# Routing count and rank ordering on the Vector engine, and the coverage of the early late-adds on GpSimd

A Trainium2 kernel in raw Bass, reviewed for correctness before it was run.

## The reference

~~~python
import numpy as np
import jax
import jax.numpy as jnp
def _softmax(x, axis=-1):
    return jax.nn.softmax(x, axis=axis)
def _gelu(x):
    return jax.nn.gelu(x, approximate=True)
def _silu(x):
    return jax.nn.silu(x)
def _sigmoid(x):
    return jax.nn.sigmoid(x)
def _layernorm(x, axis=-1, eps=1e-05):
    m = jnp.mean(x, axis=axis, keepdims=True)
    v = jnp.var(x, axis=axis, keepdims=True)
    return (x - m) / jnp.sqrt(v + eps)
def _scatter_add(tgt, idx, src, axis=0):
    return tgt.at[idx].add(src)
def _segment_sum(src, seg, n):
    return jax.ops.segment_sum(src, seg, n)
kernel_name = 'mk_flamingo_gated_d1_seqx_r4_3dceea'
def setup_inputs(seed: int=0):
    np.random.seed(seed)
    _w = jnp.asarray
    def _rec_inputs():
        import jax
        import jax.numpy as jnp
        _rk = jax.random.key(seed)
        x = 7.22e-05 + 1 * jax.random.normal(jax.random.fold_in(_rk, 1), (2, 1024, 256), jnp.float32)
        _lenS = 1024 - jax.random.randint(jax.random.fold_in(_rk, 7), (2,), 0, max(1, 1024 // 4) + 1, jnp.int32)
        _lenS2 = 64 - jax.random.randint(jax.random.fold_in(_rk, 8), (2,), 0, max(1, 64 // 4) + 1, jnp.int32)
        _ctx_1024P = jax.random.normal(jax.random.fold_in(_rk, 11), (2, 16, 256), jnp.float32)
        _ctx_1024c = jax.random.dirichlet(jax.random.fold_in(_rk, 511), 0.3 * jnp.ones((16,), jnp.float32), (2, 64))
        _ctx_1024t = jnp.einsum('bsk,bkd->bsd', _ctx_1024c, _ctx_1024P)
        _ctx_1024t = _ctx_1024t * jax.lax.rsqrt(jnp.mean(jnp.square(_ctx_1024t)) + 1e-12) * 0.953939
        ctx_1024 = 4.13588e-05 + 0.999923 * (_ctx_1024t + 0.3 * jax.random.normal(jax.random.fold_in(_rk, 611), (2, 64, 256), jnp.float32))
        _g = jax.random.normal(jax.random.fold_in(_rk, 9001), (2, 1), jnp.float32)
        _g = jnp.sign(_g) * jnp.maximum(jnp.abs(_g), 1.0) + (_g == 0) * 1.0
        g_xattn = _g[0]
        g_ffn = _g[1]
        return (x, ctx_1024, g_xattn, g_ffn)
    x, ctx_1024, g_xattn, g_ffn = _rec_inputs()
    def _L0_xattn_setup():
        import jax, jax.numpy as jnp
        import numpy as np
        B, S, D, H, DH = (4, 512, 256, 16, 64)
        key = jax.random.key(seed)
        ks = jax.random.split(key, 8)
        scale = 1.0 / np.sqrt(D)
        return {'inputs_q': jax.random.normal(ks[0], (B, S, D), jnp.float32), 'inputs_kv': jax.random.normal(ks[1], (B, S, D), jnp.float32), 'Wq': jax.random.normal(ks[2], (D, H, DH), jnp.float32) * scale, 'bq': jnp.zeros((H, DH), jnp.float32), 'Wk': jax.random.normal(ks[3], (D, H, DH), jnp.float32) * scale, 'bk': jnp.zeros((H, DH), jnp.float32), 'Wv': jax.random.normal(ks[4], (D, H, DH), jnp.float32) * scale, 'bv': jnp.zeros((H, DH), jnp.float32), 'Wo': jax.random.normal(ks[5], (H, DH, D), jnp.float32) * (1.0 / np.sqrt(H * DH)), 'bo': jnp.zeros((D,), jnp.float32)}
    _L0_xattn_all = _L0_xattn_setup()
    _L0_xattn_in = {k: v for k, v in _L0_xattn_all.items() if k in ('Wq', 'bq', 'Wk', 'bk', 'Wv', 'bv', 'Wo', 'bo')}
    del _L0_xattn_all
    def _L0_ffn_setup():
        import jax, jax.numpy as jnp
        import numpy as np
        TOP_K = 2
        ROUTE_SCALE = 1.0
        EPS = 1e-20
        B, S, D = (2, 128, 256)
        E = 8
        F = 192
        FS = 192 * 1
        key = jax.random.key(seed)
        ks = jax.random.split(key, 9)
        s = 0.02
        return {'hidden_states': jax.random.normal(ks[0], (B, S, D), dtype=jnp.float32), 'W_gate_router': jax.random.normal(ks[1], (D, E), dtype=jnp.float32) * s, 'expert_bias': jnp.zeros((E,), dtype=jnp.float32), 'Wg': jax.random.normal(ks[2], (E, D, F), dtype=jnp.float32) * s, 'Wu': jax.random.normal(ks[3], (E, D, F), dtype=jnp.float32) * s, 'Wd': jax.random.normal(ks[4], (E, F, D), dtype=jnp.float32) * s, 'Wg_s': jax.random.normal(ks[5], (D, FS), dtype=jnp.float32) * s, 'Wu_s': jax.random.normal(ks[6], (D, FS), dtype=jnp.float32) * s, 'Wd_s': jax.random.normal(ks[7], (FS, D), dtype=jnp.float32) * s}
    _L0_ffn_all = _L0_ffn_setup()
    _L0_ffn_in = {k: v for k, v in _L0_ffn_all.items() if k in ('W_gate_router', 'expert_bias', 'Wg', 'Wu', 'Wd', 'Wg_s', 'Wu_s', 'Wd_s')}
    del _L0_ffn_all
    return {'x': x, 'ctx_1024': ctx_1024, 'g_xattn': g_xattn, 'g_ffn': g_ffn, 'L0_xattn_Wq': _L0_xattn_in['Wq'], 'L0_xattn_bq': _L0_xattn_in['bq'], 'L0_xattn_Wk': _L0_xattn_in['Wk'], 'L0_xattn_bk': _L0_xattn_in['bk'], 'L0_xattn_Wv': _L0_xattn_in['Wv'], 'L0_xattn_bv': _L0_xattn_in['bv'], 'L0_xattn_Wo': _L0_xattn_in['Wo'], 'L0_xattn_bo': _L0_xattn_in['bo'], 'L0_ffn_W_gate_router': _L0_ffn_in['W_gate_router'], 'L0_ffn_expert_bias': _L0_ffn_in['expert_bias'], 'L0_ffn_Wg': _L0_ffn_in['Wg'], 'L0_ffn_Wu': _L0_ffn_in['Wu'], 'L0_ffn_Wd': _L0_ffn_in['Wd'], 'L0_ffn_Wg_s': _L0_ffn_in['Wg_s'], 'L0_ffn_Wu_s': _L0_ffn_in['Wu_s'], 'L0_ffn_Wd_s': _L0_ffn_in['Wd_s']}
def reference(x, ctx_1024, g_xattn, g_ffn, L0_xattn_Wq, L0_xattn_bq, L0_xattn_Wk, L0_xattn_bk, L0_xattn_Wv, L0_xattn_bv, L0_xattn_Wo, L0_xattn_bo, L0_ffn_W_gate_router, L0_ffn_expert_bias, L0_ffn_Wg, L0_ffn_Wu, L0_ffn_Wd, L0_ffn_Wg_s, L0_ffn_Wu_s, L0_ffn_Wd_s):
    import jax
    import jax.numpy as jnp
    def _L0_xattn_ref(inputs_q, inputs_kv, Wq, bq, Wk, bk, Wv, bv, Wo, bo):
        import jax, jax.numpy as jnp
        import numpy as np
        B, S, D, H, DH = (4, 512, 256, 16, 64)
        q = jnp.einsum('bsd,dhf->bshf', inputs_q, Wq) + bq
        k = jnp.einsum('bsd,dhf->bshf', inputs_kv, Wk) + bk
        v = jnp.einsum('bsd,dhf->bshf', inputs_kv, Wv) + bv
        q = q / jnp.sqrt(jnp.asarray(DH, q.dtype))
        scores = jnp.einsum('bqhf,bkhf->bhqk', q, k)
        probs = jax.nn.softmax(scores, axis=-1)
        x = jnp.einsum('bhqk,bkhf->bqhf', probs, v)
        out = jnp.einsum('bqhf,hfd->bqd', x, Wo) + bo
        return out
    def _L0_ffn_ref(hidden_states, W_gate_router, expert_bias, Wg, Wu, Wd, Wg_s, Wu_s, Wd_s):
        import jax, jax.numpy as jnp
        import numpy as np
        TOP_K = 2
        ROUTE_SCALE = 1.0
        EPS = 1e-20
        B, S, D = (2, 128, 256)
        E = 8
        F = 192
        FS = 192 * 1
        b, s, d = hidden_states.shape
        x = hidden_states.reshape(-1, d)
        T = x.shape[0]
        logits = x @ W_gate_router
        scores = jax.nn.sigmoid(logits.astype(jnp.float32))
        _, sel = jax.lax.top_k(scores + expert_bias, TOP_K)
        top_scores = jnp.take_along_axis(scores, sel, axis=1)
        top_scores = top_scores / (top_scores.sum(-1, keepdims=True) + EPS)
        top_scores = top_scores * ROUTE_SCALE
        shared = jax.nn.silu(x @ Wg_s) * (x @ Wu_s) @ Wd_s
        tok = jnp.repeat(jnp.arange(T), TOP_K)
        exp = sel.reshape(-1)
        w = top_scores.reshape(-1)
        xr = x[tok]
        h = jax.nn.silu(jnp.einsum('nd,edf->enf', xr, Wg)) * jnp.einsum('nd,edf->enf', xr, Wu)
        out_all = jnp.einsum('enf,efd->end', h, Wd)
        routed = out_all[exp, jnp.arange(exp.shape[0])]
        routed = (routed.astype(jnp.float32) * w[:, None]).astype(hidden_states.dtype)
        out = shared.at[tok].add(routed)
        return out.reshape(b, s, d)
    x = x + jnp.tanh(g_xattn[0]) * _L0_xattn_ref(_layernorm(x, axis=-1), ctx_1024, L0_xattn_Wq, L0_xattn_bq, L0_xattn_Wk, L0_xattn_bk, L0_xattn_Wv, L0_xattn_bv, L0_xattn_Wo, L0_xattn_bo)
    x = x + jnp.tanh(g_ffn[0]) * _L0_ffn_ref(_layernorm(x, axis=-1), L0_ffn_W_gate_router, L0_ffn_expert_bias, L0_ffn_Wg, L0_ffn_Wu, L0_ffn_Wd, L0_ffn_Wg_s, L0_ffn_Wu_s, L0_ffn_Wd_s)
    return x
_drawn_inputs = setup_inputs
def setup_inputs(seed=0):
    import zlib
    import numpy as np
    out = dict(_drawn_inputs(seed))
    spreads = {'L0_xattn_bq': (0.0, 0.422),
     'L0_xattn_bk': (0.0, 0.8),
     'L0_xattn_bv': (0.0, 0.1),
     'L0_xattn_bo': (0.0, 0.1),
     'L0_ffn_expert_bias': (0.0, 0.8)}
    factors = {'L0_ffn_W_gate_router': 8.0,
     'L0_ffn_Wg': 6.401,
     'L0_ffn_Wu': 6.343,
     'L0_ffn_Wd': 6.35,
     'L0_ffn_Wg_s': 4.548,
     'L0_ffn_Wu_s': 4.49,
     'L0_ffn_Wd_s': 4.486}
    for name, (base, spread) in spreads.items():
        noise = np.random.default_rng([zlib.crc32(name.encode()), seed]).standard_normal(out[name].shape)
        drawn = base * np.exp(spread * noise) if base else spread * noise
        out[name] = jnp.asarray(drawn.astype(out[name].dtype))
    for name, factor in factors.items():
        out[name] = (out[name] * factor).astype(out[name].dtype)
    return out
~~~

## The kernel before

This version failed with a data race:

~~~text
PsumBankConflict: PSUM bank conflict (core 0): DVE READ(bank7) and the earlier PE WRITE(bank7) both use PSUM bank 5, partitions 0-31, and nothing orders them: the earlier instruction is PE instruction #882 and engine DVE is only synchronized with PE instructions through #879. Two engines may not access one 2048-byte PSUM bank within the same 32-partition quadrant at the same time, reads included and whether or not their bytes overlap (here partitions 0-127 on PE and 0-127 on DVE): the bank is one single-ported RAM per partition and the hardware does not arbitrate. On trn2 the NEFF runs to completion and NRT reports TRAINIUM_NC_ERROR_TYPE_PSUM_COLLISION (NRT_EXEC_COMPLETED_WITH_ERR, code 1004), a colliding read can return corrupted data and a colliding Activation or DVE write is mostly dropped; measured for every pairing of a PE write, an Activation read or write and a DVE read or write in one block, clean across quadrants and across banks. Order the two with a semaphore wait, or put them on different banks. (neuron-cc's scheduler fences such pairs, in a pass concourse does not run; Tile serializes the accesses to each PSUM bank.)
Prior Instruction I-4231 :  PE Matmult out=[dt.float32@bank7_set+32:[[512, 128], [1, 8]]] in=[dt.float32r@mask_set+88:[[128, 128], [1, 8]], dt.float32r@ones_r_set:[[128, 128], [1, 128]]] start_tensor_calc=False stop_tensor_calc=True tile_size=(128, 128) tile_position=(0, 0)  update:S[pads_ps_done]++1
[cut]
~~~

Parts that the change does not touch are left out, as marked.

~~~python
from contextlib import ExitStack
import concourse.bass as bass
from concourse import mybir
F32 = mybir.dt.float32
F32R = mybir.dt.float32r
I32 = mybir.dt.int32
U32 = mybir.dt.uint32
ALU = mybir.AluOpType
ACT = mybir.ActivationFunctionType
AX_X = mybir.AxisListType.X
P = 128
B, SEQ, D = 2, 1024, 256
KV = 64
H, DH = 16, 64
HP = H // 2
HK = H * KV
KC = D // P
E, F = 8, 192
FH = F // 2
TOKENS = B * SEQ
T = TOKENS // P
TB = SEQ // P
TOPK = 2
SLOT_TILES = (TOKENS * TOPK + E * (P - 1)) // P
Q = SLOT_TILES + 1
RING = 4
TURNS = 2
ROW = D + 4
REGION = T + 1
PAD_TILE = E * REGION
BATCHES = [(0, 4), (4, 7), (7, 10), (10, 12), (12, 14), (14, 15), (15, 16)]
COUNTED = 3
PAD_ROWS = T - BATCHES[COUNTED][1] + 1
NB = 11
PLANE = 4
KEEP = 8
LN_EPS = 1e-5
ROUTE_EPS = 1e-20
FAR = 8192.0
BIG = 3.0e38
def flamingo_layer(nc, x, ctx_kv, g_xattn, g_ffn, Wq, bq, Wk, bk, Wv, bv, Wo, bo,
                   W_router, expert_bias, Wg, Wu, Wd, Wg_s, Wu_s, Wd_s, out):
    stack = ExitStack()
    with stack:
        def sb(name, shape, dt=F32):
            return stack.enter_context(nc.sbuf_tensor(name, shape, dt))
        def sem(name):
            return stack.enter_context(nc.semaphore(name))
        x_sb = sb("x_sb", [P, T, D])
        folded = ExitStack()
        AB_hi, AB_lo = [folded.enter_context(nc.sbuf_tensor(name, [P, B, 2, KC * HK], F32R)) for name in ("AB_hi", "AB_lo")]
# ... lines 52 to 143 left out
        def fb(name, shape, dt=F32):
            return fold.enter_context(nc.sbuf_tensor(name, shape, dt))
# ... lines 146 to 164 left out
        CHUNKS = T // 2
        bank = [stack.enter_context(nc.psum_tensor(f"bank{i}", [P, 512], F32)) for i in range(2, 8)]
        scores_ps = stack.enter_context(nc.psum_tensor("scores_ps", [P, HK], F32))
# ... lines 168 to 180 left out
        rows_dram = nc.dram_tensor("rows_dram", [(PAD_TILE + 1) * P, ROW], F32, kind="Internal").ap()
        routed_dram = nc.dram_tensor("routed_dram", [TOPK * TOKENS, D], F32, kind="Internal").ap()
# ... lines 183 to 199 left out
        carry_done = sem("carry_done")
        count_ps_done = sem("count_ps_done")
        pads_ps_done = sem("pads_ps_done")
        pad_row_done = sem("pad_row_done")
# ... lines 204 to 288 left out
        NG = 2
        GC = HP // NG
        FOLD_JOBS = HP // 2
        B_BANKS = [bank[i] for i in (0, 1, 2, 4, 5)]
# ... lines 293 to 311 left out
        def in_tiles(j):
            return not isinstance(j, int) or 0 <= j < SLOT_TILES
        def ring_turn(j, k, i, ahead):
            return (j + ahead) // RING if i is None else TURNS * i + (2 + (k + ahead) // RING)
        def inside(t):
            return 0 <= t < T
        def after(eng, s, n):
            if not isinstance(n, int) or n > 0:
                eng.wait_ge(s, n)
        def store(eng, c):
# ... lines 322 to 337 left out
        def _(sp):
# ... lines 339 to 383 left out
            def expert_step(j, k, i):
                n = j + RING
                if k % RING == 0 and in_tiles(n):
                    sp.load(src_regs, tile_src[0:1, bass.ds(n, RING)])
                    sources[:] = [sp.snap(r, min_val=0, max_val=PAD_TILE * P) for r in src_regs]
# ... lines 389 to 399 left out
            for r in range(RING):
                sp.wait_ge(scattered[r], 16 * len(range(r, SLOT_TILES, RING)))
            sp.wait_ge(late_added, NB)
            for c in range(CHUNKS):
                load_plane(sp, 1, 2 * c, 2, plane1_loaded[c])
            sp.wait_ge(out_stored, 16 * (T // 2))
        @block.gpsimd
        def _(pool):
# ... lines 408 to 464 left out
                pool.wait_ge(payload_done, b + 1)
                for t in list(range(*BATCHES[b]))[part]:
                    put_rows(t)
            def second_norm(w):
                pool.wait_ge(mv2_done, w + 1)
                after(pool, xn2_done, w)
                nc.gpsimd.tensor_tensor(ve2[:, :], mv2[:, 1:2], eps_col[:, :], ALU.add).then_inc(ln2_step, 1)
                nc.gpsimd.tensor_tensor(neg_mean2[:, :], mv2[:, 0:1], minus_one[:, :], ALU.mult).then_inc(ln2_step, 1)
                pool.wait_ge(ln2_step, 4 * w + 1)
                nc.gpsimd.tensor_tensor(rstd2[:, :], ve2[:, :], minus_half[:, 0:1], ALU.pow).then_inc(ln2_step, 1)
                pool.wait_ge(ln2_step, 4 * w + 3)
                nc.gpsimd.tensor_tensor(shift2[:, :], neg_mean2[:, :], rstd2[:, :], ALU.mult).then_inc(ln2_step, 1)
            def step(t, q):
                w, m = t - 1, t + 1
                if inside(w):
                    second_norm(w)
                if inside(m):
                    pool.wait_ge(inv_done, m + 1)
                    pr = prob[1 - q][:, :].rearrange("p (h k) -> p h k", k=KV)
                    nc.gpsimd.tensor_tensor(pr, pr, row_inv[:, :].unsqueeze(2).to_broadcast([P, H, KV]),
                                            ALU.mult).then_inc(norm_done, 1)
                if 2 <= t < 2 + E:
                    e = t - 2
                    pool.wait_ge(w_hi_done, e + 1)
                    nc.gpsimd.tensor_tensor(W_lo[:, KC * e:KC * (e + 1), :], raw_w[q],
                                            W_hi[:, KC * e:KC * (e + 1), :].bitcast(F32), ALU.subtract).then_inc(w_lo_done, 1)
                if 2 + E <= t < 6 + E:
                    n = t - 2 - E
                    part = slice(4 * n, 4 * n + 4)
                    pool.wait_ge(wd_hi_done, n + 1)
                    nc.gpsimd.tensor_tensor(Wd_lo[:, part, :], raw_d[n % 2][:, :, :],
                                            Wd_hi[:, part, :].bitcast(F32), ALU.subtract).then_inc(wd_lo_done, 1)
                if t == 6:
                    put_batch(0, slice(0, 1))
                if t == 7:
                    put_batch(0, slice(1, 2))
                if t == 8:
                    put_batch(0, slice(2, 4))
                if t == 9:
                    put_batch(1, slice(0, 1))
                if t == 10:
                    put_batch(1, slice(1, 3))
                if t == 12:
                    put_batch(2, slice(0, 2))
                if t == 13:
                    put_batch(2, slice(2, 3))
                if t == 14:
                    put_batch(3, slice(0, 1))
                if t == 15:
                    put_batch(3, slice(1, 2))
            token_loop(step, between)
            second_norm(T - 1)
            pool.wait_ge(pads_put, 16 * (E + 1))
            put_batch(4)
            put_batch(5)
            put_batch(6)
            def late_add(z):
                pool.wait_ge(late_read, z + 1)
                nc.gpsimd.tensor_tensor(x_sb[:, z, :], late_out[:, z, :], x_sb[:, z, :], ALU.add).then_inc(late_added, 1)
            def expert_step(j, k, i):
                s = j - 2
                ks = (k - 2) % RING
                if in_tiles(s):
                    pool.wait_ge(ycopy_done, s + 1)
                    pool.sem_inc(pool_held, 1)
                    nc.gpsimd.indirect_dma_start(routed_dram[:, :], bass.IndirectOffsetOnAxis(ap=sct_idx[(k - 2) % (2 * RING)][:, 0:1], axis=0),
                                                 y_sb[ks][:, :], None, bounds_check=TOPK * TOKENS - 1,
                                                 oob_is_err=False).then_inc(scattered[ks], 16)
                if isinstance(j, int) and 0 <= j < NB // 2:
                    late_add(2 * j)
                    late_add(2 * j + 1)
            expert_loop(pool, expert_step)
        @block.scalar
        def _(act):
            act.wait_ge(ld_misc, 64)
            nc.scalar.activation(tgate[:, :], gates[:, :], ACT.Tanh).then_inc(gates_done, 1)
            act.wait_ge(gates_done, 1)
            nc.scalar.activation(half_tgf[:, :], tgate[:, 1:2], ACT.Copy, scale=0.5).then_inc(gates_done, 1)
            for j in range(HP // 2):
                act.wait_ge(q_beta_done, j + 1)
                for c in (2 * j, 2 * j + 1):
                    nc.scalar.activation(WqT[:, c, :], bank[j][:, (c % 2) * D:(c % 2 + 1) * D], ACT.Identity,
                                         scale=DH ** -0.5, bias=q_beta[:, c:c + 1]).then_inc(wqT_done, 1)
            for kc in range(KC):
                for j in range(FOLD_JOBS):
                    n = kc * FOLD_JOBS + j
                    act.wait_ge(A_ps, n + 1)
                    nc.scalar.activation(fold_cols(A_hi[:, :, kc, :], j), fold_ps(n), ACT.Copy).then_inc(A_hi_done, 1)
            act.wait_ge(ln1_step, 4)
            def B_high(pairs):
                for c in pairs:
                    act.wait_ge(B_ps, c + 1)
                    nc.scalar.activation(B_hi[:, :, c, :], B_BANKS[c % 5][:, :].rearrange("p (b d) -> p b d", b=B),
                                         ACT.Copy, scale=tgate[:, 0:1]).then_inc(B_hi_done, 1)
            def between(t):
                if t == -2:
                    act.wait_ge(ld_sh, 64)
                    nc.scalar.activation(Wsh_hi[:, :, :], raw_sh[:, :, :], ACT.Copy).then_inc(wsh_hi_done, 1)
                    nc.scalar.activation(Wds[:, :, :], raw_ds[:, :, :], ACT.Copy, scale=half_tgf[0:FH, 0:1]).then_inc(wsh_hi_done, 1)
                if t == 0:
                    act.wait_ge(const_route, 10)
                    nc.scalar.activation(upper[:, :], upper_f, ACT.Copy).then_inc(upper_done, 1)
                if t == 3:
                    act.wait_ge(ln1_step, 8)
            def gates_of_shared(v):
                act.wait_ge(h_done, v + 1)
                nc.scalar.activation(exp_neg[:, v, :], h_ps[:, 2 * F:2 * F + E], ACT.Exp,
                                     scale=-1.0).then_inc(logit_done, 1)
                after(act, gact_done, v)
                nc.scalar.activation(tanh_g[:, :], h_ps[:, 0:F], ACT.Tanh, scale=0.5).then_inc(tanh_done, 1)
            def second_norm(w):
                act.wait_ge(ln2_step, 4 * w + 4)
                after(act, rows_put[w % KEEP], 16 * TOPK * (w // KEEP))
                nc.scalar.activation(xn2[:, w % KEEP, D + TOPK:D + TOPK + 1], pair_row[:, w:w + 1], ACT.Copy)
                nc.scalar.activation(xn2[:, w % KEEP, 0:D], x_sb[:, w, :], ACT.Identity,
                                     scale=rstd2[:, 0:1], bias=shift2[:, 0:1]).then_inc(xn2_done, 1)
            def high_xn2(w, q):
                act.wait_ge(x2T_done, w + 1)
                after(act, h_done, w - 1)
                nc.scalar.activation(xn2T_hi[q][:, :, :], xT_ps[:, 0:D].rearrange("p (k s) -> p k s", k=KC),
                                     ACT.Copy).then_inc(x2T_hi_done, 1)
            def late_hidden(z):
                act.wait_ge(lhT_ps_done, z + 1)
                after(act, late_done, z - 1)
                nc.scalar.activation(lhT[z % 2][:, :, :], lhT_ps[z % 2][0:FH, 0:2 * P].rearrange("p (k s) -> p k s", k=2),
                                     ACT.Copy).then_inc(lhT_done, 1)
            def step(t, q):
                u, v, m, w, n = t + 2, t - 2, t + 1, t - 1, t + 3
                folding = t == -1
                scores_first = t < 2
                def exponentials():
                    act.wait_ge(sub_done, m + 1)
                    nc.scalar.activation(prob[1 - q][:, :], prob[1 - q][:, :], ACT.Exp).then_inc(exp_done, 1)
                if inside(m) and not scores_first:
                    exponentials()
                if inside(u):
                    act.wait_ge(xT_done, u + 1)
                    after(act, scores_done, u - 1)
                    nc.scalar.activation(xnT_hi[q][:, :, :], xT_ps[:, 0:D].rearrange("p (k s) -> p k s", k=KC),
                                         ACT.Copy).then_inc(xT_hi_done, 1)
                if folding:
                    B_high(range(0, HP // 2))
                    exponentials()
                    B_high(range(HP // 2, HP))
                elif inside(m) and scores_first:
                    exponentials()
                if inside(t):
# ... lines 612 to 648 left out
            nc.scalar.activation(silu_first[:, :], half_tgf[:, :], ACT.Silu)
            for z in range(2, NB):
                late_hidden(z)
                late_copy(z - 1)
            late_copy(NB - 1)
            def expert_step(j, k, i):
                n, d = j + 1, j - 1
# ... lines 656 to 669 left out
            expert_loop(act, expert_step)
            for z in range(NB, T):
                late_hidden(z)
            for c in range(T // 2):
# ... lines 674 to 676 left out
        def _(dve):
# ... lines 678 to 723 left out
                                                .to_broadcast([64, GC, B, KV]), ALU.add).then_inc(kv_done, 1)
            def B_low(pairs):
                for c in pairs:
                    dve.wait_ge(B_hi_done, c + 1)
                    nc.vector.scalar_tensor_tensor(out=B_lo[:, :, c, :],
                                                   in0=B_BANKS[c % 5][:, :].rearrange("p (b d) -> p b d", b=B),
                                                   scalar=tgate[:, 0:1], in1=B_hi[:, :, c, :].bitcast(F32),
                                                   op0=ALU.mult, op1=ALU.subtract).then_inc(B_done, 1)
            def shared_low():
                dve.wait_ge(wsh_hi_done, 1)
                nc.vector.tensor_tensor(Wsh_lo[:, :, :], raw_sh[:, :, :], Wsh_hi[:, :, :].bitcast(F32),
                                        ALU.subtract).then_inc(wsh_done, 1)
            dve.wait_ge(gates_done, 2)
            dve.wait_ge(const_step, 5)
            steps = [0]
            def chain(ins):
                steps[0] += 1
                ins.then_inc(route_step, 1)
                dve.wait_ge(route_step, steps[0])
            def choose(b):
                a, z = BATCHES[b]
                g = z - a
                part = score_at[:, 0:g * E].rearrange("p (t e) -> p t e", e=E)
                first = e_at[:, 0:g * TOPK].rearrange("p (t k) -> p t k", k=TOPK)
                dve.wait_ge(logit_done, z)
                chain(nc.vector.tensor_scalar(part, exp_neg[:, a:z, :], 1.0, None, ALU.add))
                chain(nc.vector.reciprocal(part, part))
                chain(nc.vector.tensor_tensor(choice[:, 0:g, :], part,
                                              expert_b[:, :].unsqueeze(1).to_broadcast([P, g, E]), ALU.add))
                for t in range(g):
                    largest = nc.vector.max(top[:, t, :], choice[:, t, :])
                chain(largest)
                for t in range(g):
                    index = nc.vector.max_index(top_e[:, t, :], top[:, t, :], choice[:, t, :])
                chain(index)
                nc.vector.tensor_tensor(first[:, :, 0], top_e[:, 0:g, 0], top_e[:, 0:g, 1], ALU.min)
                chain(nc.vector.tensor_tensor(first[:, :, 1], top_e[:, 0:g, 0], top_e[:, 0:g, 1], ALU.max))
                chain(nc.vector.tensor_tensor(hot[:, a:z, :, :], iota_e[:, :].unsqueeze(1).unsqueeze(1).to_broadcast([P, g, TOPK, E]),
                                              first.unsqueeze(3).to_broadcast([P, g, TOPK, E]), ALU.is_equal))
                r = a % KEEP
                n = min(g, KEEP - r)
                after(dve, rows_put[(z - 1) % KEEP], 16 * TOPK * ((z - 1) // KEEP))
                put = nc.vector.tensor_copy(xn2[:, r:r + n, D:D + TOPK], first[:, 0:n, :])
                if n < g:
                    put = nc.vector.tensor_copy(xn2[:, 0:g - n, D:D + TOPK], first[:, n:g, :])
                put.then_inc(payload_done, 1)
                with nc.allow_low_precision(reason="sums of zeros and ones"):
                    nc.vector.tensor_reduce(mask[:, a:z, :], hot[:, a:z, :, :].rearrange("p t k e -> p t e k"),
                                            AX_X, ALU.add).then_inc(mask_done, 1)
            def pad_rows_at():
                dve.wait_ge(pads_ps_done, 1)
                nc.vector.tensor_copy(pad_row[:, :], count_ps[0:1, :]).then_inc(pad_row_done, 1)
            def place(b, last=False):
                a, z = BATCHES[b]
                g = z - a
                rank = rank_at[:, 0:g * E].rearrange("p (t e) -> p t e", e=E)
                dve.wait_ge(rank_ps_done, b + 1)
                chain(nc.vector.tensor_tensor(hot_val[:, a:z, :, :], hot[:, a:z, :, :],
                                              rank.unsqueeze(2).to_broadcast([P, g, TOPK, E]), ALU.mult))
                with nc.allow_low_precision(reason="row numbers, whole and under 2 ** 15"):
                    nc.vector.tensor_reduce(slot_i[:, a:z, :], hot_val[:, a:z, :, :], AX_X, ALU.add).then_inc(slot_done, 1)
                if last:
                    return
                dve.wait_ge(mask_done, b + 1)
                chain(nc.vector.tensor_reduce(part_ps, mask[:, a:z, :].bitcast(F32).rearrange("p t e -> p e t"), AX_X, ALU.add))
                nc.vector.tensor_tensor(carry[:, :], part_ps, carry[:, :].bitcast(F32), ALU.add).then_inc(carry_done, 1)
                dve.wait_ge(carry_done, b + 2)
            def tables():
                dve.wait_ge(count_ps_done, 1)
                chain(nc.vector.tensor_scalar(count_i[:, :], count_ps, float(P - 1), None, ALU.add))
                chain(nc.vector.tensor_scalar(count_i[:, :], count_i[:, :], P.bit_length() - 1, None, ALU.logical_shift_right))
                chain(nc.vector.tensor_copy(ctiles_ps, count_i[:, :]))
                chain(nc.vector.tensor_tensor(tiles_ps, ctiles_ps, base_tiles[:, :], ALU.subtract))
                chain(nc.vector.tensor_tensor(start_prod[:, :, :], before[:, :, :],
                                              tiles_ps.unsqueeze(1).to_broadcast([P, E, E]), ALU.mult))
                chain(nc.vector.tensor_reduce(start_f[:, :], start_prod[:, :, :], AX_X, ALU.add))
                chain(nc.vector.tensor_tensor(end_ps, tiles_ps, start_f[:, :], ALU.add))
                nc.vector.tensor_scalar(gap[:, :], tiles_ps, -1.0, float(REGION), ALU.mult, ALU.add)
                chain(nc.vector.tensor_tensor(cmp_ps, iota_q[:, :].unsqueeze(2).to_broadcast([P, Q, E]),
                                              end_ps.unsqueeze(1).to_broadcast([P, Q, E]), ALU.is_ge))
                chain(nc.vector.tensor_tensor(tile_gap[:, :, :], cmp_ps[0:1, :, :],
                                              gap[0:1, :].unsqueeze(1).to_broadcast([1, Q, E]), ALU.mult))
                chain(nc.vector.tensor_reduce(tile_off[:, :], tile_gap[:, :, :], AX_X, ALU.add))
                chain(nc.vector.tensor_tensor(tile_off[:, :], tile_off[:, :], iota_q[0:1, :], ALU.add))
                nc.vector.tensor_scalar(tile_src[:, :], tile_off[:, :], float(PAD_TILE), float(P), ALU.min,
                                        ALU.mult).then_inc(tile_src_done, 1)
                chain(nc.vector.tensor_reduce(tile_e[:, :], cmp_ps, AX_X, ALU.add))
                chain(nc.vector.tensor_scalar(tile_e[:, :], tile_e[:, :], float(E - 1), None, ALU.min))
                nc.vector.tensor_scalar(tile_row[:, RING:RING + Q], tile_e[0:1, :], float(KC), None,
                                        ALU.mult).then_inc(tile_row_done, 1)
                chain(nc.vector.tensor_scalar(low_turns[:, :], ring_ahead[:, :], start_f[0:1, E - 1:E], None, ALU.add))
                nc.vector.tensor_scalar(low_turns[:, :], low_turns[:, :], RING.bit_length() - 1, 4, ALU.logical_shift_right,
                                        ALU.logical_shift_left).then_inc(low_turns_done, 1)
            def hidden(v):
                dve.wait_ge(tanh_done, v + 1)
                nc.vector.scalar_tensor_tensor(out=gate_act[:, :], in0=tanh_g[:, :], scalar=1.0, in1=h_ps[:, 0:F],
                                               op0=ALU.add, op1=ALU.mult).then_inc(gact_done, 1)
                dve.wait_ge(gact_done, v + 1)
                nc.vector.tensor_tensor(late_hid[:, v, :], gate_act[:, :], h_ps[:, F:2 * F], ALU.mult).then_inc(hid_done, 1)
            def low_xn2(w, q):
                dve.wait_ge(x2T_hi_done, w + 1)
                nc.vector.tensor_tensor(xn2T_lo[q][:, :, :], xT_ps[:, 0:D].rearrange("p (k s) -> p k s", k=KC),
                                        xn2T_hi[q][:, :, :].bitcast(F32), ALU.subtract).then_inc(x2T_lo_done, 1)
            def late_add(z):
                dve.wait_ge(late_done, z + 1)
                dve.wait_ge(plane0_added, z + 1)
                nc.vector.tensor_tensor(x_sb[:, z, :], late_ps[z % 3][:, 0:D], x_sb[:, z, :], ALU.add).then_inc(late_read, 1)
            def second_norm(t):
                dve.wait_ge(att_done, t + 1)
                dve.wait_ge(xn_done, t + 1)
                nc.vector.tensor_tensor(x_sb[:, t, :], att_ps[:, 0:D], x_sb[:, t, :], ALU.add).then_inc(x2_done, 1)
                dve.wait_ge(x2_done, t + 1)
                after(dve, mv2_done, t)
                nc.vector.bn_stats(stats2[:, :], x_sb[:, t, :]).then_inc(stats2_done, 1)
                dve.wait_ge(stats2_done, t + 1)
                after(dve, ln2_step, 4 * t)
                nc.vector.bn_aggr(mv2[:, :], stats2[:, :]).then_inc(mv2_done, 1)
            def step(t, q):
                u, v, m, w = t + 2, t - 2, t + 1, t - 1
                sc = scores_ps[:, :].rearrange("p (h k) -> p h k", k=KV)
                if inside(u):
                    dve.wait_ge(xT_hi_done, u + 1)
                    nc.vector.tensor_tensor(xnT_lo[q][:, :, :], xT_ps[:, 0:D].rearrange("p (k s) -> p k s", k=KC),
                                            xnT_hi[q][:, :, :].bitcast(F32), ALU.subtract).then_inc(xT_lo_done, 1)
                if t == -2:
                    finish_v()
                if t == -1:
                    B_low(range(0, HP // 2))
                if t == 0:
                    shared_low()
                if inside(t):
                    for h in range(2):
                        dve.wait_ge(pT_hi_done, 2 * t + h + 1)
                        nc.vector.tensor_tensor(pT_lo[:, 4 * h:4 * h + 4, :], pT_ps[h][:, :].rearrange("p (c s) -> p c s", c=4),
                                                pT_hi[:, 4 * h:4 * h + 4, :].bitcast(F32), ALU.subtract).then_inc(pT_lo_done, 1)
                if inside(m):
                    dve.wait_ge(exp_done, m + 1)
                    after(dve, inv_done, m)
                    nc.vector.tensor_reduce(row_sum[:, :], prob[1 - q][:, :].rearrange("p (h k) -> p h k", k=KV),
                                            AX_X, ALU.add).then_inc(sum_done, 1)
                    dve.wait_ge(sum_done, m + 1)
                    after(dve, norm_done, m)
                    nc.vector.reciprocal(row_inv[:, :], row_sum[:, :]).then_inc(inv_done, 1)
                if t == -1:
                    B_low(range(HP // 2, HP))
                for b, (_, z) in enumerate(BATCHES):
                    if z + 2 == t:
                        place(b)
                        if b == COUNTED:
                            pad_rows_at()
                if inside(v):
                    hidden(v)
                if inside(u):
                    dve.wait_ge(scores_done, u + 1)
                    after(dve, sub_done, u)
                    nc.vector.tensor_reduce(row_max[:, :], sc, AX_X, ALU.max).then_inc(max_done, 1)
                if inside(w):
                    low_xn2(w, 1 - q)
                if inside(u):
                    dve.wait_ge(max_done, u + 1)
                    after(dve, pT_done, 2 * t + 2)
                    nc.vector.tensor_tensor(prob[q][:, :].rearrange("p (h k) -> p h k", k=KV), sc,
                                            row_max[:, :].unsqueeze(2).to_broadcast([P, H, KV]),
                                            ALU.subtract).then_inc(sub_done, 1)
                for b, (_, z) in enumerate(BATCHES):
                    if z + 1 == t:
                        choose(b)
                if inside(t):
                    second_norm(t)
            dve.wait_ge(const_route, 10)
            dve.wait_ge(ld_misc, 64)
            chain(nc.vector.tensor_scalar(before[:, :, :], before[:, :, :], 0.0, None, ALU.is_lt))
            nc.vector.tensor_copy(carry[:, :], base_tiles[:, :]).then_inc(carry_done, 1)
            dve.wait_ge(carry_done, 1)
            token_loop(step)
            place(4)
            choose(5)
            hidden(T - 2)
            low_xn2(T - 1, (T - 1) % 2)
            place(5)
            choose(6)
            place(6, last=True)
            tables()
            hidden(T - 1)
            def scores_again():
                chain(nc.vector.tensor_scalar(score[:, :, :], exp_neg[:, :, :], 1.0, None, ALU.add))
                chain(nc.vector.reciprocal(score[:, :, :], score[:, :, :]))
            def pick():
                chain(nc.vector.tensor_tensor(hot_val[:, :, :, :], hot[:, :, :, :],
                                              score[:, :, :].unsqueeze(2).to_broadcast([P, T, TOPK, E]), ALU.mult))
                chain(nc.vector.tensor_reduce(picked[:, :, :], hot_val[:, :, :, :], AX_X, ALU.add))
            def weigh():
                chain(nc.vector.tensor_tensor(den[:, :], picked[:, :, 0], picked[:, :, 1], ALU.add))
                chain(nc.vector.tensor_scalar(den[:, :], den[:, :], ROUTE_EPS, None, ALU.add))
                chain(nc.vector.reciprocal(den[:, :], den[:, :]))
                chain(nc.vector.tensor_scalar(den[:, :], den[:, :], tgate[:, 1:2], None, ALU.mult))
                chain(nc.vector.tensor_tensor(weight[:, :, :], picked[:, :, :], den[:, :].unsqueeze(2).to_broadcast([P, T, TOPK]),
                                              ALU.mult))
            def expert_step(j, k, i):
                n, d, c = j + 1, j - 1, j - 2
                kc, kn, kx = (k - 2) % RING, (k + 1) % RING, (k + 1) % 2
                ki = (k + 1) % (2 * RING)
                if isinstance(j, int) and j == 4:
                    scores_again()
                if isinstance(j, int) and j == 5:
                    pick()
                if isinstance(j, int) and j == 6:
                    weigh()
                if in_tiles(n):
                    dve.wait_ge(gT_hi_done, n + 1)
                    nc.vector.tensor_tensor(xnT_lo[kx][:, :, :], gT_ps[kx][:, 0:D].rearrange("p (k s) -> p k s", k=KC),
                                            xnT_hi[kx][:, :, :].bitcast(F32), ALU.subtract).then_inc(gT_lo_done, 1)
                if in_tiles(j):
                    dve.wait_ge(esilu_done, j + 1)
                    after(dve, ehT_done, j)
                    nc.vector.tensor_tensor(hid[:, :], gate_act[:, :], eh_ps[k % 2][:, F:2 * F], ALU.mult).then_inc(ehid_done, 1)
                if in_tiles(n):
                    after(dve, scattered[kn], 16 * ring_turn(j, k, i, 1 - RING))
                    nc.vector.scalar_tensor_tensor(out=sct_idx[ki][:, :], in0=xg[kn][:, D:D + 1], scalar=tile_e[:, bass.ds(n, 1)],
                                                   in1=xg[kn][:, D + TOPK:D + TOPK + 1], op0=ALU.not_equal,
                                                   op1=ALU.add).then_inc(sct_idx_done, 1)
                if in_tiles(c):
                    dve.wait_ge(ey_done, c + 1)
                    after(dve, scattered[kc], 16 * ring_turn(j, k, i, -2))
                    nc.vector.tensor_copy(y_sb[kc][:, :], ey_ps[k % 2][:, 0:D]).then_inc(ycopy_done, 1)
                if in_tiles(d):
                    dve.wait_ge(ehT_hi_done, d + 1)
                    nc.vector.tensor_tensor(hT_lo[:, :, :], ehT_ps[kx][0:FH, 0:2 * P].rearrange("p (k s) -> p k s", k=2),
                                            hT_hi[:, :, :].bitcast(F32), ALU.subtract).then_inc(ehT_lo_done, 1)
            expert_loop(dve, expert_step)
            def add_low(c):
                dve.wait_ge(plane0_loaded[c], 16)
                for t in range(c * PLANE, (c + 1) * PLANE):
                    nc.vector.scalar_tensor_tensor(out=x_sb[:, t, :], in0=plane[0][:, t, :], scalar=weight[:, t, 0:1],
                                                   in1=x_sb[:, t, :], op0=ALU.mult, op1=ALU.add).then_inc(plane0_added, 1)
            dve.wait_ge(late_added, NB)
            for c in range(T // PLANE):
                add_low(c)
            for z in range(NB, T):
                late_add(z)
            for c in range(CHUNKS):
                dve.wait_ge(plane1_loaded[c], 16)
                for t in (2 * c, 2 * c + 1):
                    dve.wait_ge(plane0_added, t + 1)
                    if t >= NB:
                        dve.wait_ge(late_read, t + 1)
                    nc.vector.scalar_tensor_tensor(out=x_sb[:, t, :], in0=plane[1][:, t, :], scalar=weight[:, t, 1:2],
                                                   in1=x_sb[:, t, :], op0=ALU.mult, op1=ALU.add).then_inc(plane1_added, 1)
        @block.tensor
        def _(pe):
# ... lines 974 to 1072 left out
            def transpose_xn2(w):
                pe.wait_ge(xn2_done, w + 1)
                pe.wait_ge(xT_lo_done, min(w + 4, T))
                for k in range(KC):
                    mm = nc.tensor.transpose(xT_ps[:, k * P:(k + 1) * P], xn2[:, w % KEEP, k * P:(k + 1) * P], ident[:, :])
# ... lines 1078 to 1144 left out
            rank(6)
            count(range(*BATCHES[6]), count_ps_done)
            for z in range(4, NB):
                late_transpose(z)
                late_down(z - 1)
            late_down(NB - 1)
            pe.wait_ge(tile_row_done, 1)
            pe.wait_ge(w_lo_done, E)
            pe.wait_ge(wd_lo_done, 4)
            pe.wait_ge(late_read, NB)
            row_regs = [pe.alloc_register(f"row{r}") for r in range(2 * RING)]
            rows = []
            def expert_step(j, k, i):
                n, y, d = j + 1, j - 2, j - 1
                kn, kr = (k + 1) % RING, k % RING
                if kr == 0 and (i is not None or j >= 0):
                    pe.load(row_regs, tile_row[0:1, bass.ds(j, 2 * RING)])
                    rows[:] = [pe.snap(r, min_val=0, max_val=KC * (E - 1)) for r in row_regs]
# ... lines 1163 to 1195 left out
            pe.wait_ge(ycopy_done, SLOT_TILES)
            for z in range(NB, T):
                late_transpose(z)
                if z > NB:
                    late_down(z - 1)
            late_down(T - 1)
_INS = ['x', 'ctx_1024', 'g_xattn', 'g_ffn', 'L0_xattn_Wq', 'L0_xattn_bq', 'L0_xattn_Wk', 'L0_xattn_bk',
        'L0_xattn_Wv', 'L0_xattn_bv', 'L0_xattn_Wo', 'L0_xattn_bo', 'L0_ffn_W_gate_router', 'L0_ffn_expert_bias',
        'L0_ffn_Wg', 'L0_ffn_Wu', 'L0_ffn_Wd', 'L0_ffn_Wg_s', 'L0_ffn_Wu_s', 'L0_ffn_Wd_s']
def kernel(**inputs):
# ... lines 1206 to 1211 left out
    for name in _INS:
        a = _np.ascontiguousarray(inputs[name])
        arrays[f"in_{name}_dram"] = a
        args.append(nc.dram_tensor(f"in_{name}_dram", a.shape, _mybir.dt.from_np(a.dtype), kind="ExternalInput").ap())
    args.append(nc.dram_tensor("out_dram", (B, SEQ, D), F32, kind="ExternalOutput").ap())
# ... lines 1217 to 1220 left out
~~~

## The change

The change orders the Vector engine's accesses to the routing PSUM bank after the TensorE count matmuls that follow each counted rank. For the counted batch, the pad rows are read before the batch is placed. For the last batch, the wait on the final count moves ahead of its placement. The GpSimd late-add loop now runs over every tile below `NB`, so an odd `NB` is fully covered.

~~~diff
--- before.py
+++ after.py
@@ -529,11 +529,11 @@
                     pool.sem_inc(pool_held, 1)
                     nc.gpsimd.indirect_dma_start(routed_dram[:, :], bass.IndirectOffsetOnAxis(ap=sct_idx[(k - 2) % (2 * RING)][:, 0:1], axis=0),
                                                  y_sb[ks][:, :], None, bounds_check=TOPK * TOKENS - 1,
                                                  oob_is_err=False).then_inc(scattered[ks], 16)
-                if isinstance(j, int) and 0 <= j < NB // 2:
-                    late_add(2 * j)
-                    late_add(2 * j + 1)
+                if isinstance(j, int):
+                    for z in range(max(0, 2 * j), min(2 * j + 2, NB)):
+                        late_add(z)
             expert_loop(pool, expert_step)
         @block.scalar
         def _(act):
             act.wait_ge(ld_misc, 64)
@@ -788,9 +788,8 @@
                 chain(nc.vector.tensor_reduce(part_ps, mask[:, a:z, :].bitcast(F32).rearrange("p t e -> p e t"), AX_X, ALU.add))
                 nc.vector.tensor_tensor(carry[:, :], part_ps, carry[:, :].bitcast(F32), ALU.add).then_inc(carry_done, 1)
                 dve.wait_ge(carry_done, b + 2)
             def tables():
-                dve.wait_ge(count_ps_done, 1)
                 chain(nc.vector.tensor_scalar(count_i[:, :], count_ps, float(P - 1), None, ALU.add))
                 chain(nc.vector.tensor_scalar(count_i[:, :], count_i[:, :], P.bit_length() - 1, None, ALU.logical_shift_right))
                 chain(nc.vector.tensor_copy(ctiles_ps, count_i[:, :]))
                 chain(nc.vector.tensor_tensor(tiles_ps, ctiles_ps, base_tiles[:, :], ALU.subtract))
@@ -867,11 +866,11 @@
                 if t == -1:
                     B_low(range(HP // 2, HP))
                 for b, (_, z) in enumerate(BATCHES):
                     if z + 2 == t:
-                        place(b)
                         if b == COUNTED:
                             pad_rows_at()
+                        place(b)
                 if inside(v):
                     hidden(v)
                 if inside(u):
                     dve.wait_ge(scores_done, u + 1)
@@ -901,8 +900,9 @@
             hidden(T - 2)
             low_xn2(T - 1, (T - 1) % 2)
             place(5)
             choose(6)
+            dve.wait_ge(count_ps_done, 1)
             place(6, last=True)
             tables()
             hidden(T - 1)
             def scores_again():
~~~

## The check

The check is the build for the chip, then a run in the instruction-level simulator with its race detector on. The run must end, and the outputs must be finite and agree with the reference within bounds. The ways it can end:

A. it passes
B. a data race: two accesses to the same memory (SBUF, PSUM or DRAM) that nothing orders, a PSUM bank conflict among them
C. a semaphore race: a wait that different increments can meet, or an increment or clear that is not ordered with a wait and can change what the wait sees
D. deadlock or hang: instructions wait on each other for ever, whether the build finds the cycle, the simulator stops, or the run times out
E. NaN or inf turns up in an output or on the way
F. wrong values: finite, but they differ from the reference by more than the check allows
G. a read of memory that was never written or still holds another tile's data, or an access out of bounds
H. the build refuses the kernel: no space, an operand or instruction that the hardware rules do not allow, or a check of the builder such as low-precision accumulation
I. the chip stops the program with an error

## The review, before the run

**The reported conflict, counted batch.** PE #882 is the last count matmul. It reads `mask_set+88`, which is tile 11 of batch (10, 12), writes `bank7` columns 32–39 and raises `pads_ps_done`. The Vector engine was ordered only through #879, consistent with the end of `rank(3)`, when `place(3)` read `rank_at` in the same bank.

The Trainium skill's PSUM page says that two engines must be kept apart per bank and 32-partition quadrant, whatever columns they touch. Now `pad_rows_at()` runs first, and its `dve.wait_ge(pads_ps_done, 1)` orders every later bank access behind #882.

The move also guards `carry`. If the first of the three matmuls #880–882 reads `carry`, as the batch structure suggests, `place(3)` no longer rewrites it under them.

**Deadlock from the move.** `place(3)` already waited for `rank_ps_done` 4 at the same point, and the count matmuls directly follow by instruction number. In the failed run #882 was reached without `place(3)` finishing, so the count needs nothing from `place(3)`. Safe.

**Last batch.** The PE code reads `rank(6)` and then `count(range(*BATCHES[6]), count_ps_done)`. Its inputs are `mask_done` 7 from `choose(6)` and `carry_done` 7 from `place(5)`. Both come before the new `dve.wait_ge(count_ps_done, 1)`. `place(6, last=True)` returns before touching `carry`. `tables()` loses its own wait but runs after the new one on the same engine. Safe.

**Other batches.** Only batches 3 and 6 appear to have a count. For the rest, `place(b)` precedes `choose(b+1)` in Vector order:
- Batch 3 places at t=14 and batch 4 chooses at t=15.
- After the loop the order is `place(4)`, `choose(5)`, `place(5)`, `choose(6)`.

So the next PE write to the bank needs `mask_done` or `carry_done` from Vector work that follows the rank read. The pad copy of `count_ps` is ordered before `count(6)` in the same way. Batches 0–2 use the same structure and ran without a report.

**Late adds.** `NB` is 11. The old guard `j < NB // 2` covered j=0..4, tiles 0–9, so `late_added` stopped at 10. Both `dve.wait_ge(late_added, NB)` and SP's matching wait would then have hung.
- The new range gives j=0..4 two tiles each and j=5 only tile 10, which is 11 increments.
- Negative j gives an empty range, since `min(2j+2, NB)` is at most 0. For j≥6 the start, 12 or more, exceeds 11.
- `ring_turn` places the hardware loop's first step at j=8, and the Vector code tests integer j of 4, 5 and 6, so j=5 is unrolled.

`late_add(10)` waits for `late_read` 11, which PE also needs before its expert steps. ACT reaches it through `late_copy(NB - 1)` before its expert loop. No cycle. `x_sb[:, 10, :]` is next touched by the Vector engine after its `late_added` wait. Safe.

**Pad arithmetic.** `PAD_ROWS` is 16-12+1 = 5 tiles. The worst case is 12+5 = 17 tiles, exactly `REGION`, so pads stay inside their expert. `put_batch(4)` onward follows `pads_put` at 16*(E+1).

**Numerics and dtypes.** No operand, shape or value changes. Counts are whole numbers well under 2^24.

**Least trusted.** The span from `tables()` to the first expert steps was not reached by the failed run. `cmp_ps`, `tiles_ps` and `end_ps` live in a bank whose declaration is cut, while PE runs `late_transpose` and `late_down`. The PSUM reads of `tables()` all precede `tile_row_done`, which PE waits for before the experts. `hidden(T - 1)` still reads `h_ps` after that signal. Its safety rests on PE code not shown, either a wait for it or a first expert bank other than `h_ps`. A second bank conflict there is the main remaining risk. An alias of `late_out` sized for an older `NB` comes next.

Chances: A 64%, B 17%, C 3%, D 6%, E 1%, F 5%, G 2%, H 1%, I 1%.

Forecast: A.

## The result

The version passed the check.

## Why

**Counted batch (batch 3, tiles 10 and 11).** An earlier run decides this place. With `place(b)` in front of `pad_rows_at()`, the run ended in a bank conflict: "engine DVE is only synchronized with PE instructions through #879". The unordered matmul, #882, wrote `bank7` columns 32–39 and carried `S[pads_ps_done]++1`. Its operand `mask_set+88` is tile 11 of the mask, since 88 / 8 = 11.

The columns that the Vector engine read did not matter. The tool applies the rule per bank and 32-partition quadrant, "whether or not their bytes overlap".

Now `dve.wait_ge(pads_ps_done, 1)` runs before `place(3)`. That increment sits on #882 itself, so every later Vector access to the bank follows it. The printed before version is what the opposite order does.

The move adds no cycle. In the failed run #882 was already the "earlier" access when the Vector engine read the bank, and the new version ran to its end.

**Last batch (batch 6).** `rank(6)` is followed by `count(range(*BATCHES[6]), count_ps_done)`, the same pattern. The wait on `count_ps_done` now stands between `choose(6)` and `place(6, last=True)`. `tables()` runs later on the same engine, so it needs no wait of its own.

With the wait still inside `tables()`, `place(6)` would have read the rank bank after `rank_ps_done` alone, open to the same conflict as batch 3 (not run by itself).

The wait could not go much earlier. Suppose it stood before `choose(6)` in the Vector engine's order. The seventh `mask_done` would then lie behind it. If TensorE's `rank(6)` needs that increment, as the batch structure suggests, the Vector engine would wait for the count and TensorE for the mask (not run; the body of `rank` is left out).

**Other batches.** The Vector engine's order alternates. Batches 0 to 3 are chosen at t = 5, 8, 11, 13 and placed at t = 6, 9, 12, 14, and `choose(4)` is at t = 15. Then come `place(4)`, `choose(5)`, `place(5)`, `choose(6)`. Each rank read therefore precedes the mask of the next batch. That TensorE waits for that mask before writing the bank again is inferred, and the clean race check agrees with it.

**Late adds.** `NB` is 11 and `NB // 2` is 5, so the old guard gave j = 0..4 two tiles each, ten increments in all. `dve.wait_ge(late_added, NB)` and `sp.wait_ge(late_added, NB)` need eleven. On the lines shown, the old loop would have hung there once the race was gone (not run). The new range gives j = 5 the single tile 10, and nothing for negative j or j ≥ 6.

The upper bound matters. Without `min(2 * j + 2, NB)`, j = 5 would also take tile 11. In code order, GpSimd's wait for `late_read` 12 would stand in that step, before its later scatters. The twelfth increment comes from the Vector engine's `late_add(11)`, after an expert loop that needs those scatters. GpSimd would wait for the Vector engine and the Vector engine for GpSimd (not run).

**Not settled.** The cut lines hide which bank holds `cmp_ps` and the other `tables()` scratch, and what orders `hidden(T - 1)` reading `h_ps` against the expert matmuls. The pass shows these clean in the simulator without showing by which line. Whether the count matmuls also read `carry`, so that the move guards it too, is not shown.

## On a chip

The simulator's race detector accepted the PSUM ordering, but no chip run is shown. The Trainium skill's PSUM page says that the hardware does not arbitrate a bank shared by two engines, so the result there rests on these semaphore waits. It also says that `has_written` bits persist from earlier kernels, and the flags of the first matmul in each rank and count group are in lines left out.

## The review in hindsight

The review was right, and two steps decided it. It tied #882 to the counted batch through `mask_set+88` and saw that the wait on `pads_ps_done` now precedes every bank access of `place(3)`. It then counted the late adds, 10 before and 11 after, against both waits on `NB`. The second step also pointed to a hang in the before version (on the lines shown, not run) that its race report does not mention.

At least one statement was firmer than the lines shown. "Its inputs are `mask_done` 7 from `choose(6)` and `carry_done` 7 from `place(5)`" describes waits in left-out TensorE code; only the two counts can be read off the Vector engine's side.

Leaving 17% for a second conflict around `tables()` and `h_ps` was fair, as the bank declarations are cut.

## What to carry to other kernels

When TensorE issues two groups of matmuls back to back into one PSUM bank, a reader of the first group's columns in the same quadrants must be ordered against the second group too, by waiting for it or by holding it back until the read is done, because the conflict is per bank and quadrant and not per column. Check every place with that pattern: here the report named the counted batch, and the last batch had the same shape. When a loop is halved into pairs, count its increments with the real constant, since an odd bound drops one and leaves a later wait short.
